# A change to a kernel

A Trainium2 kernel in Tile. Each change is traced through the code before it is run; then its result is given, and at the end why.

## The inputs

The reference program's inputs, by name, type and shape:

~~~text
L0_attn_x: float32 [1, 2048, 512]
L0_attn_w_qkv: float32 [512, 1536]
L0_attn_w_out: float32 [512, 512]
L0_attn_q_gain: float32 [16]
L0_ffn_gate_w: float32 [512, 8]
L0_ffn_w_gate: float32 [8, 512, 352]
L0_ffn_w_up: float32 [8, 512, 352]
L0_ffn_w_down: float32 [8, 352, 512]
L0_ffn_sw_gate: float32 [512, 704]
L0_ffn_sw_up: float32 [512, 704]
L0_ffn_sw_down: float32 [704, 512]
~~~

## The kernel

This version passes the check below. Parts that the changes do not touch are left out, as marked.

~~~python
from contextlib import ExitStack
import numpy as np
import concourse.bass as bass
import concourse.tile as tile
from concourse import mybir
from concourse.masks import make_causal_mask, make_identity
from concourse._compat import with_exitstack
F32 = mybir.dt.float32
AF = mybir.ActivationFunctionType
ALU = mybir.AluOpType
AX = mybir.AxisListType
PSUM = bass.MemoryType.PSUM
P = 128
S = 2048
DM = 512
NH = 16
HD = 32
NC = DM // P
QB = 512
NB = S // QB
NT = S // P
TPB = QB // P
NE = 8
HE = 352
EPS_QK = 1e-6
EPS_LN = 1e-5
MASKED = -1e30
GAIN_MAX = 40.0
def rope_table():
    half = HD // 2
    inv_freq = np.float32(10000.0) ** (-np.arange(half, dtype=np.float32) / np.float32(half))
    theta = np.arange(S, dtype=np.float32)[:, None] * inv_freq[None, :]
    return np.concatenate([np.cos(theta), np.sin(theta)], axis=1).astype(np.float32)
# ... lines 34 to 36 left out
):
    nc = tc.nc
    with (
        tc.tile_pool(name="fconst", bufs=1) as fc,
        tc.tile_pool(name="f1", bufs=1) as f1,
        tc.tile_pool(name="f2", bufs=2) as f2,
        tc.tile_pool(name="f3", bufs=3) as f3,
        tc.tile_pool(name="fps_s", bufs=2, space=PSUM) as ps_s,
        tc.tile_pool(name="fps_av", bufs=1, space=PSUM) as ps_av,
        tc.tile_pool(name="fps_m", bufs=3, space=PSUM) as ps_m,
    ):
        ones = fc.tile([P, 32], F32, name="ones")
        nc.gpsimd.memset(ones, 1.0)
        KV, Q, PR = 7, 4, 3
        taken = [0]
        def carve(n, c):
            taken[0] += n
            return mem[:, taken[0] - n : taken[0]].rearrange("p (c m) -> p c m", c=c)
# ... lines 55 to 63 left out
        def psum(name):
            if scores_idle[0]:
                lone[0] += 1
                if lone[0] % 7 in (3, 5):
                    lone[1] = ps_s.tile([P, 2, QB], F32, tag="s", name=name)
                    return lone[1][:, 0, :]
                if lone[0] % 7 in (4, 6):
                    return lone[1][:, 1, :]
            return ps_m.tile([P, QB], F32, tag="m", name=name)
        due = {}
        now = [0]
        def later(k, what):
            due.setdefault(now[0] + k, []).append(what)
        def x_transposed(t):
            def step():
                pst = psum(f"fps_xT{t}")
                for c in range(NC):
                    nc.tensor.transpose(pst[:, c * P : (c + 1) * P], xs[t][:, c * P : (c + 1) * P], ident)
                nc.scalar.copy(xT[:, t, :], pst)
            return [step]
# ... lines 84 to 87 left out
            def part(cs):
                if not ps:
                    ps.append(psum(f"fps_qkv{u}_{tl}")[:, 0 : 3 * P].rearrange("p (s m) -> p s m", s=3))
                for c in cs:
                    nc.tensor.matmul(
                        ps[0],
                        xT[:, t, c * P : (c + 1) * P],
                        wq_sb[c].rearrange("p (s m) -> p s m", s=3)[:, :, g * P : (g + 1) * P],
                        start=(c == 0),
                        stop=(c == NC - 1),
                    )
            def first():
                part((0, 1))
            def second():
                part((2, 3))
                nc.scalar.copy(qk_at[u % 2][:, tl, :].rearrange("p (s m) -> p s m", s=2), ps[0][:, 0:2, :])
                nc.scalar.copy(v_at[u % KV][:, tl, :], ps[0][:, 2, :])
                if tl == TPB - 1:
                    norm_rope(u)
            return [first, second]
        def norm_rope(u):
# ... lines 109 to 112 left out
            rn = small.tile([P, 2 * NH], F32, tag="rn", name=f"frn{u}")
# ... lines 114 to 122 left out
            def squares():
                nc.scalar.activation(sq, flat, AF.Square)
            def lengths():
                nc.vector.tensor_reduce(rn, sq.rearrange("p (h d) -> p h d", d=HD), AX.X, ALU.add)
            seed = []
            def roots():
                seed.append(inv_sqrt_seed(nc, small, rn, EPS_QK, f"frn{u}"))
            def scale():
                inv_sqrt_step(nc, small, rn, rn, EPS_QK, seed[0], f"frn{u}")
                gains4 = gain[:, 4 * g : 4 * g + 4].unsqueeze(1).to_broadcast([P, TPB, 4])
                nc.vector.tensor_tensor(rn4[:, :, 0, :], rn4[:, :, 0, :], gains4, ALU.mult)
                nc.vector.tensor_tensor(heads, heads, rn.unsqueeze(2).to_broadcast([P, 2 * NH, HD]), ALU.mult)
# ... lines 135 to 158 left out
        EARLY = 2
        def qk_transposed(u, s):
            def step():
                psr = psum(f"fps_qkT{u}_{s}")
                for tl in range(TPB):
                    nc.tensor.transpose(
                        psr[:, tl * P : (tl + 1) * P], qk_at[u % 2][:, tl, s * P : (s + 1) * P], ident
                    )
                dst = q_at[u % Q] if s == 0 else k_at[u % KV].rearrange("p t m -> p (t m)")
                if s == 0:
                    nc.vector.tensor_copy(dst, psr)
                else:
                    nc.scalar.copy(dst, psr)
                ready.add((u, s))
            return step
        res = {}
        def fetch(t):
            res[t] = f3.tile([P, DM], F32, tag="res", name=f"fres{t}")
            nc.sync.dma_start(res[t], x[0, t * P : (t + 1) * P, :])
        def project(t):
            ps = []
            def part(gs):
                if not ps:
                    ps.append(psum(f"fps_o{t}"))
                for g in gs:
                    nc.tensor.matmul(
                        ps[0], xs[t][:, g * P : (g + 1) * P], wo_sb[:, g, :], start=(g == 0), stop=(g == NC - 1)
                    )
            def first():
                part((0, 1))
            def second():
# ... lines 190 to 192 left out
                stats = small.tile([P, 6], F32, tag="ln_stats", name=f"fstats{t}")
                nc.vector.bn_stats(stats, r)
                mv = small.tile([P, 2], F32, tag="ln_mv", name=f"fmv{t}")
                nc.vector.bn_aggr(mv, stats)
                seed = []
                def normed():
                    rstd = small.tile([P, 1], F32, tag="ln_rstd", name=f"frstd{t}")
                    inv_sqrt_step(nc, small, rstd, mv[:, 1:2], EPS_LN, seed[0], f"fln{t}")
                    nc.vector.tensor_scalar(xs[t], r, mv[:, 0:1], rstd, ALU.subtract, ALU.mult)
                    nc.sync.dma_start(x1d[t * P : (t + 1) * P, :], xs[t])
                    shorts.append((now[0] + 1, gate_transposed(t), None))
                    if t + 2 < NT:
                        fetch(t + 2)
# ... lines 206 to 208 left out
        def gate_transposed(t):
            def step():
                psx = psum(f"fps_x1T{t}")
                for c in range(NC):
                    nc.tensor.transpose(psx[:, c * P : (c + 1) * P], xs[t][:, c * P : (c + 1) * P], ident)
                x1T = x1T_at[t]
                nc.scalar.copy(x1T, psx)
                x1T_done(t, x1T)
                shorts.insert(0, (now[0] + 1, gate(t, x1T), None))
            return step
        def gate(t, x1T):
            def step():
                pg = psum(f"fps_gate{t}")
                for c in range(NC):
                    nc.tensor.matmul(
                        pg[:, 0:NE], x1T[:, c * P : (c + 1) * P], gw[:, c, :], start=(c == 0), stop=(c == NC - 1)
                    )
                nc.vector.tensor_copy(logits[:, t, :], pg[:, 0:NE])
            return step
        units = [(g, b, kt) for g in range(NC) for b in range(NB) for kt in range(TPB * (b + 1))]
        NU = len(units)
# ... lines 230 to 233 left out
        def offset(n):
            g, b, kt = units[n]
            return max(0, kt * P - b * QB)
        pss = {}
        def scores(n):
# ... lines 239 to 241 left out
            pss[n] = [ps_s.tile([P, 2, QB], F32, tag="s", name=f"fps_s{n}_{j}") for j in range(2)]
# ... lines 243 to 251 left out
        def exps(n, j):
            off = offset(n)
            nc.scalar.activation(
                pr_at[n % PR][:, 2 * j : 2 * j + 2, off:], pss[n][j][:, :, off:], AF.Exp, bias=neg_gmax
            )
            if j == 1:
                del pss[n]
        def causal(n):
            g, b, kt = units[n]
            if kt >= b * TPB:
                off = offset(n)
                d = pr_at[n % PR][:, :, off : off + P]
                nc.gpsimd.affine_select(d, d, [[0, 4], [1, P]], ALU.is_ge, 0.0, base=0, channel_multiplier=-1)
        def sums(n):
# ... lines 266 to 270 left out
            if kt == 1:
                accs[g, b] = (
                    f2.tile([P, 3, QB], F32, tag="acc3", name=f"facc3_{g}_{b}"),
                    f2.tile([P, 1, QB], F32, tag="acc1", name=f"facc1_{g}_{b}"),
# ... lines 275 to 282 left out
        def values(n):
# ... lines 284 to 286 left out
            if kt == 0:
                avs[g, b] = ps_av.tile([P, QB], F32, tag="av", name=f"fps_av{g}_{b}")
# ... lines 289 to 296 left out
            if kt == TPB * b + TPB - 1:
                y = f2.tile([P, QB], F32, tag="y", name=f"fy{g}_{b}")
                nc.scalar.copy(y, avs.pop((g, b)))
                shorts.insert(0, (now[0] + 1, normalize(g, b, y), None))
        def normalize(g, b, y):
            def step():
                pm = psum(f"fps_sum{g}_{b}")
                for i in range(4):
                    acc = accs[g, b][i // 3]
                    nc.tensor.matmul(pm[32 * i : 32 * i + 32, :], ones, acc[:, i % 3, :], start=True, stop=True)
                del accs[g, b]
                rec = f1.tile([P, QB], F32, tag="rec", name=f"frec{g}_{b}")
                nc.scalar.activation(rec, pm, AF.Ln)
                nc.scalar.activation(rec, rec, AF.Exp, scale=-1.0)
                later(1, lambda: divide(rec, pm))
            def divide(rec, pm):
                nc.vector.tensor_tensor(pm, pm, rec, ALU.mult)
                nc.vector.scalar_tensor_tensor(rec, pm, -2.0, rec, ALU.add, ALU.mult)
                by_tile = lambda a: a.rearrange("p (t m) -> p t m", t=TPB)
                nc.vector.scalar_tensor_tensor(
                    xa[:, b * TPB : (b + 1) * TPB, g * P : (g + 1) * P], by_tile(y), -1.0, by_tile(rec), ALU.mult, ALU.mult
                )
                if g == NC - 1:
                    if b == 0:
                        fetch(0)
                        fetch(1)
                    queue.extend((None, project(b * TPB + tl)) for tl in range(TPB))
# ... lines 324 to 329 left out
        def may_start(u, n):
            if u is None:
                return True
            old = u - KV
            return (u < 2 or (u - 2, 1) in ready) and (old < 0 or n - 2 > last_of[old // NB * NB + NB - 1])
        def long_step(n):
            if not running:
                if not queue or not may_start(queue[0][0], n):
                    return False
                running.extend(queue.pop(0)[1])
            running.pop(0)()
            if not running and not read and (not queue or queue[0][0] is None):
                read.append(n)
                x_is_read()
            return True
        def short_step(n):
            for i, (at, step, u) in enumerate(shorts):
                if at <= n and (u is None or u < Q or n > last_of[u - Q]):
                    del shorts[i]
                    step()
                    return True
            return False
        with tc.manual_schedule():
            tiles = [(u, tl) for u in range(NB) for tl in range(TPB)]
            def tile_step(i):
                if i + 2 < NT:
                    x_transposed(i + 2)[0]()
                for step in qkv(*tiles[i]):
                    step()
# ... lines 359 to 372 left out
            while n < NU + 2 or queue or running or shorts or due:
# ... lines 374 to 387 left out
                if n < NT - EARLY * TPB:
                    tile_step(n + EARLY * TPB)
                else:
                    long_step(n)
                if 0 <= n - 2 < NU:
# ... lines 393 to 399 left out
EW = 2 * NC * HE + 3 * DM
NTILES = (2 * S + NE * (P - 1)) // P
I32 = mybir.dt.int32
def load_expert(nc, dst, g_src, u_src, d_src):
    n = NC * HE
    full = HE // P
    nc.sync.dma_start(dst[:, 0:n].rearrange("p (c h) -> p c h", c=NC), g_src.rearrange("(c p) h -> p c h", p=P))
    nc.sync.dma_start(dst[:, n : 2 * n].rearrange("p (c h) -> p c h", c=NC), u_src.rearrange("(c p) h -> p c h", p=P))
    d = dst[:, 2 * n :].rearrange("p (c m) -> p c m", c=3)
    nc.sync.dma_start(d[:, 0:full, :], d_src[0 : full * P, :].rearrange("(c p) m -> p c m", p=P))
    nc.sync.dma_start(d[0 : HE - full * P, full, :], d_src[full * P : HE, :])
def inv_sqrt(nc, pool, dst, src, eps, name):
    n = src.shape[-1]
    y = pool.tile([P, n], F32, tag=f"is_y{n}", name=f"{name}_y")
    w = pool.tile([P, n], F32, tag=f"is_w{n}", name=f"{name}_w")
    nc.vector.tensor_scalar(src, src, eps, None, ALU.add)
    nc.vector.tensor_scalar(y.bitcast(I32), src.bitcast(I32), -0.5, float(0x5F3759DF), ALU.mult, ALU.add)
    for i in range(3):
        nc.vector.tensor_tensor(w, src, y, ALU.mult)
        nc.vector.scalar_tensor_tensor(w, w, -0.5, y, ALU.mult, ALU.mult)
        nc.vector.scalar_tensor_tensor(dst if i == 2 else y, w, 1.5, y, ALU.add, ALU.mult)
def inv_sqrt_seed(nc, pool, src, eps, name):
    n = src.shape[-1]
    y = pool.tile([P, n], F32, tag=f"is_y{n}", name=f"{name}_y")
    nc.scalar.activation(y, src, AF.Ln, bias=eps)
    nc.scalar.activation(y, y, AF.Exp, scale=-0.5)
    return y
def inv_sqrt_step(nc, pool, dst, src, eps, y, name):
    n = src.shape[-1]
    w = pool.tile([P, n], F32, tag=f"is_w{n}", name=f"{name}_w")
    nc.vector.scalar_tensor_tensor(w, src, eps, y, ALU.add, ALU.mult)
    nc.vector.scalar_tensor_tensor(w, w, -0.5, y, ALU.mult, ALU.mult)
    nc.vector.scalar_tensor_tensor(dst, w, 1.5, y, ALU.add, ALU.mult)
def shared_parts(shared):
    full = 2 * HE // P * P
    cut = lambda lo, n, c: shared[:, lo : lo + n].rearrange("p (c h) -> p c h", c=c)
    n = NC * full
    return cut(0, n, NC), cut(n, n, NC), cut(2 * n, NC * P, NC), cut(2 * n + NC * P, (full // P + 1) * DM, full // P + 1)
def load_shared_expert(nc, shared, sw_gate, sw_up, sw_down):
    wg, wu, wm, wd = shared_parts(shared)
    full = 2 * HE // P * P
    half = P // 2
    by_chunk = lambda a: a.rearrange("(c p) h -> p c h", p=P)
    nc.sync.dma_start(wg, by_chunk(sw_gate[:, 0:full]))
    nc.sync.dma_start(wu, by_chunk(sw_up[:, 0:full]))
    nc.sync.dma_start(wm[:, :, 0:half], by_chunk(sw_gate[:, full:]))
    nc.sync.dma_start(wm[:, :, half:], by_chunk(sw_up[:, full:]))
    nc.sync.dma_start(wd[:, 0 : full // P, :], by_chunk(sw_down[0:full, :]))
    nc.sync.dma_start(wd[half:, full // P, :], sw_down[full:, :])
def gate_logits(tc, xs, gw, logits, ident, x1T_place, x1T_done):
    nc = tc.nc
    with tc.tile_pool(name="ps_gl", bufs=2, space=PSUM) as ps_gl:
        for t in range(NT):
            pst = ps_gl.tile([P, DM], F32, tag="x", name=f"ps_glT{t}")
            for c in range(NC):
                nc.tensor.transpose(pst[:, c * P : (c + 1) * P], xs[t][:, c * P : (c + 1) * P], ident)
            x1T = x1T_place(t)
            nc.scalar.copy(x1T, pst)
            x1T_done(t, x1T)
            pg = ps_gl.tile([P, NE], F32, tag="g", name=f"ps_gl{t}")
# ... lines 460 to 462 left out
def sparse_moe(tc, big, shared, xs, ident, logits, w_gate, w_up, w_down, x1d, x1Td, x1T_kept, idxd, yd, accd, out):
    nc = tc.nc
    NHC = (HE + P - 1) // P
    widths = [min(P, HE - c * P) for c in range(NHC)]
    with (
        tc.tile_pool(name="mconst", bufs=1) as mc,
        tc.tile_pool(name="m1", bufs=1) as m1,
        tc.tile_pool(name="m2", bufs=2) as m2,
        tc.tile_pool(name="m4", bufs=4) as m4,
        tc.tile_pool(name="m5", bufs=5) as m5,
        tc.tile_pool(name="ps_x", bufs=1, space=PSUM) as ps_x,
        tc.tile_pool(name="ps_gu", bufs=2, space=PSUM) as ps_gu,
        tc.tile_pool(name="ps_h", bufs=1, space=PSUM) as ps_h,
        tc.tile_pool(name="ps_d", bufs=2, space=PSUM) as ps_d,
    ):
        ones = mc.tile([P, P], F32, name="mones")
        nc.gpsimd.memset(ones, 1.0)
        lent_early = big[:, 5 * EW + NT // 2 * DM : 6 * EW]
        before = lent_early[:, 0:P]
        nc.gpsimd.affine_select(before, ones, [[1, P]], ALU.is_gt, 0.0, base=0, channel_multiplier=-1)
        rank = lent_early[:, P : 2 * P].rearrange("p (t e) -> p t e", t=NT)
        for e in range(NE):
            nc.gpsimd.memset(rank[:, :, e : e + 1], float(NE - e))
        table = mc.tile([P, NTILES], I32, name="table")
        nc.gpsimd.iota(table, [[P, NTILES]], base=0, channel_multiplier=0)
        tile_starts = mc.tile([P, NTILES], F32, name="tile_starts")
        nc.vector.tensor_copy(tile_starts, table)
        number = mc.tile([P, NT], I32, name="number")
        nc.gpsimd.iota(number, [[P, NT]], base=0, channel_multiplier=1)
        rows_of = mc.tile([P, NTILES], I32, name="rows_of")
        taken = [(NE - 1) * EW]
        def lent(n):
            taken[0] += n
            return big[:, taken[0] - n : taken[0]]
        CH = 6
        BT = 2
        W = BT * P
        def hidden(a):
            return a.rearrange("p (c m) -> p c m", c=CH)
        hid_lent = [hidden(lent(CH * W)) for _ in range(2)]
        spare = m1.tile([P, CH * W], F32, name="spare")
        def layer_norm(dst, src, name):
            stats = m2.tile([P, 6], F32, tag="ln_stats", name=f"stats{name}")
            nc.vector.bn_stats(stats, src)
            mv = m2.tile([P, 2], F32, tag="ln_mv", name=f"mv{name}")
            nc.vector.bn_aggr(mv, stats)
            rstd = m2.tile([P, 1], F32, tag="ln_rstd", name=f"rstd{name}")
            inv_sqrt(nc, m2, rstd, mv[:, 1:2], EPS_LN, f"ln{name}")
            nc.vector.tensor_scalar(dst, src, mv[:, 0:1], rstd, ALU.subtract, ALU.mult)
        def by_expert(name):
            return lent(NT * NE).rearrange("p (t e) -> p t e", t=NT)
        sc = by_expert("sc")
        def wide(a):
            return a.unsqueeze(2).to_broadcast([P, NT, NE])
        def reduced(src, op, name):
            r = mc.tile([P, NT], F32, name=name)
            nc.vector.tensor_reduce(r, src, AX.X, op)
            return r
        nc.vector.tensor_tensor(sc, logits, wide(reduced(logits, ALU.max, "lmax")), ALU.subtract)
        nc.scalar.activation(sc, sc, AF.Exp)
        rsum = mc.tile([P, NT], F32, name="rsum")
        nc.vector.reciprocal(rsum, reduced(sc, ALU.add, "lsum"))
        nc.vector.tensor_tensor(sc, sc, wide(rsum), ALU.mult)
        hots, tops = [], []
# ... lines 527 to 543 left out
        pc = ps_h.tile([P, 2, NE * NT], F32, tag="h", name="ps_count")
        def count():
            nc.tensor.matmul(pc[:, 0, :], before, flat, start=True, stop=True)
            nc.tensor.matmul(pc[:, 1, :], ones, flat, start=True, stop=True)
        slot_i = mc.tile([P, 2, NT], I32, name="slot_i")
        upto_flat = lent(NE * NT)
        slot_f, of_tile_f = (lent(2 * NT).rearrange("p (k t) -> p k t", k=2) for _ in range(2))
        def place():
            tot = sc.rearrange("p t e -> p (t e)")
            nc.vector.tensor_copy(tot, pc[:, 1, :])
            upto = upto_flat.rearrange("p (e t) -> p e t", e=NE)
            nc.vector.tensor_tensor_scan(
                upto_flat, chain.rearrange("p e t -> p (e t)"), tot, 0.0, ALU.mult, ALU.add
            )
            up_i = m1.tile([P, NE], I32, name="up_i")
            nc.vector.tensor_scalar(up_i, upto[:, :, NT - 1], float(P - 1), None, ALU.add)
            pos = upto
            nc.vector.tensor_tensor(upto_flat, pc[:, 0, :], upto_flat, ALU.add)
            nc.vector.tensor_tensor(upto_flat, upto_flat, tot, ALU.subtract)
            whole_i = m1.tile([P, NE], I32, name="whole_i")
            nc.vector.tensor_scalar(whole_i, up_i, 7, 7, ALU.arith_shift_right, ALU.logical_shift_left)
            whole = m1.tile([P, NE], F32, name="whole")
            nc.vector.tensor_copy(whole, whole_i)
            ends = m1.tile([P, NE], F32, name="ends")
            nc.vector.tensor_tensor_scan(ends, ones[:, 0:NE], whole, 0.0, ALU.mult, ALU.add)
            first = m1.tile([P, NE], F32, name="first_slot")
            nc.vector.tensor_tensor(first, ends, whole, ALU.subtract)
            nc.vector.tensor_tensor(pos, pos, first.unsqueeze(2).to_broadcast([P, NE, NT]), ALU.add)
            slot = slot_f
            for k in range(2):
                mine = chain
                nc.vector.tensor_tensor(mine, pos, by_e[k], ALU.mult)
                nc.vector.tensor_reduce(slot[:, k, :], mine.rearrange("p e t -> p t e"), AX.X, ALU.add)
            nc.vector.tensor_copy(slot_i, slot)
            of_tile = m1.tile([P, 2, NT], I32, name="of_tile")
            nc.vector.tensor_scalar(of_tile, slot_i, 7, None, ALU.arith_shift_right)
            nc.vector.tensor_copy(of_tile_f, of_tile)
            nc.vector.tensor_scalar(slot, slot, float(NTILES), None, ALU.mult)
            nc.vector.scalar_tensor_tensor(slot, of_tile_f, float(1 - P * NTILES), slot, ALU.mult, ALU.add)
            at = m1.tile([P, 2, NT], I32, name="slot_at")
            nc.vector.tensor_copy(at, slot)
            past = m5.tile([P, DM], F32, tag="row", name="past")[:, 0 : NTILES * (NE - 1)]
            past = past.rearrange("p (i e) -> p i e", i=NTILES)
            nc.vector.tensor_tensor(
                past,
                ends[:, 0 : NE - 1].unsqueeze(1).to_broadcast([P, NTILES, NE - 1]),
                tile_starts.unsqueeze(2).to_broadcast([P, NTILES, NE - 1]),
                ALU.is_le,
            )
            expert = tile_starts
            nc.vector.tensor_reduce(expert, past, AX.X, ALU.add)
            nc.vector.tensor_scalar(table, expert, float(EW), None, ALU.mult)
            stores = []
            for t in range(NT):
                for k in range(2):
                    store = nc.gpsimd.indirect_dma_start(
                        idxd,
                        bass.IndirectOffsetOnAxis(ap=at[:, k, t : t + 1], axis=0),
                        number[:, t : t + 1],
                        None,
                    )
                    for other in stores:
                        tc.declare_no_dep(store.ins, other.ins, reason="no two tokens have the same slot")
                    stores.append(store)
            nc.gpsimd.dma_start(rows_of, idxd.rearrange("(p i) o -> p (i o)", i=NTILES))
        def load_routed(e):
            load_expert(nc, big[:, e * EW : (e + 1) * EW], w_gate[e], w_up[e], w_down[e])
        HALF = NT // 2
        NBL = NT // BT
        wg, wu, wm, wd = shared_parts(shared)
        hids, held = {}, {}
        def block_of_x(b):
            if b < NBL // 2:
                a = x1T_kept[:, b * BT * DM : (b + 1) * BT * DM]
            else:
                n = b - NBL // 2
                a = spare[:, 0 : BT * DM] if n == 0 else big[:, (n - 1) * BT * DM : n * BT * DM]
            return a
        def read_block(b):
            n = b - NBL // 2
            nc.sync.dma_start(block_of_x(b), x1Td[:, n * BT * DM : (n + 1) * BT * DM])
        def hid_of(b):
            if b == NBL // 2 - 1:
                return hidden(spare[:, :])
            if b < NBL // 2:
                return hid_lent[b % 2]
            return hidden(big[:, (3 * BT * DM + b % 2 * CH * W) :][:, 0 : CH * W])
        def shared_up(b, j):
            x = block_of_x(b).rearrange("p (t c m) -> p t c m", t=BT, c=NC)
            hid = hid_of(b)
            name = f"s{b}_{j}"
            def product(tag, w, lo):
                ps = ps_gu.tile([P, W], F32, tag=tag, name=f"ps_{tag}{name}")
                for c in range(NC):
                    nc.tensor.matmul(
                        ps.rearrange("p (t m) -> p t m", t=BT),
                        w[:, c, lo : lo + P],
                        x[:, :, c, :],
                        start=(c == 0),
                        stop=(c == NC - 1),
                    )
                return ps
            if j < CH - 1:
                pg = product("g", wg, j * P)
                act = m2.tile([P, HE], F32, tag="h", name=f"act{name}")[:, 0:W]
                nc.scalar.activation(act, pg, AF.Silu)
                pu = product("u", wu, j * P)
                nc.vector.tensor_tensor(hid[:, j, :], pu, act, ALU.mult)
            else:
                half = P // 2
                pm = product("u", wm, 0)
                act = m2.tile([P, HE], F32, tag="h", name=f"act{name}")[:, 0:W]
                nc.scalar.activation(act[half:, :], pm[:half, :], AF.Silu)
                nc.vector.tensor_tensor(hid[half:, j, :], pm[half:, :], act[half:, :], ALU.mult)
        def shared_down(b, done):
            hid = hid_of(b)
            for tl in range(BT):
                t = b * BT + tl
                pd = ps_d.tile([P, DM], F32, tag="d", name=f"ps_ds{t}")
                for j in range(CH):
                    lo = 0 if j < CH - 1 else P // 2
                    nc.tensor.matmul(
                        pd,
                        hid[lo:, j, tl * P : (tl + 1) * P],
                        wd[lo:, j, :],
                        start=(j == 0),
                        stop=(j == CH - 1),
                    )
                done(t, pd)
        DIRECT = 2 * BT
        def row_of(t):
            if t < DIRECT:
                held[t] = xs[t]
            else:
                held[t] = m5.tile([P, DM], F32, tag="row", name=f"x1_{t}")
                nc.sync.dma_start(held[t], x1d[t * P : (t + 1) * P, :])
        def first_done(t, pd):
            x1 = held.pop(t)
            acc = m5.tile([P, DM], F32, tag="row", name=f"acc{t}") if t < DIRECT else x1
            nc.vector.tensor_tensor(acc, pd, x1, ALU.add)
            nc.sync.dma_start(accd[t * P : (t + 1) * P, :], acc)
        class Tile:
            pass
        def fetch(i):
            if i < NTILES:
                r = m5.tile([P, DM], F32, tag="row", name=f"rows{i}")
                nc.gpsimd.indirect_dma_start(
                    r, None, x1d, bass.IndirectOffsetOnAxis(ap=rows_of[:, i : i + 1], axis=0)
                )
                fetched[i] = r
        fetched = {}
        def transposed(i):
            src = fetched.pop(i)
            pst = ps_x.tile([P, NC, P], F32, tag="x", name=f"ps_xT{i}")
            for c in range(NC):
                nc.tensor.transpose(pst[:, c, :], src[:, c * P : (c + 1) * P], ident)
            xT = m2.tile([P, NC, P], F32, tag="xT", name=f"xT{i}")
            nc.any.tensor_copy(xT, pst)
            return xT
        def hidden_transposed(i, h):
            ph = ps_h.tile([P, NHC, P], F32, tag="h", name=f"ps_hT{i}")
            for c, w in enumerate(widths):
                nc.tensor.transpose(ph[:w, c, :], h[:, c * P : c * P + w], ident)
            hT = m2.tile([P, NHC, P], F32, tag="hT", name=f"hT{i}")
            nc.any.tensor_copy(hT[:, 0 : NHC - 1, :], ph[:, 0 : NHC - 1, :])
            nc.any.tensor_copy(hT[: widths[-1], NHC - 1, :], ph[: widths[-1], NHC - 1, :])
            return hT
        def down(i, hT, at_e):
            pd = ps_d.tile([P, DM], F32, tag="d", name=f"ps_dr{i}")
            for c, w in enumerate(widths):
                nc.tensor.matmul(
                    pd,
                    hT[:w, c, :],
                    big[:w, bass.ds(at_e + (2 * NC * HE + c * DM), DM)],
                    start=(c == 0),
                    stop=(c == NHC - 1),
                )
            y = m4.tile([P, DM], F32, tag="y", name=f"y{i}")
            nc.any.tensor_copy(y, pd)
            nc.sync.dma_start(yd[i * P : (i + 1) * P, :], y)
        def with_experts(t, acc):
            for k in range(2):
                y = m4.tile([P, DM], F32, tag="y", name=f"y{k}_{t}")
                nc.gpsimd.indirect_dma_start(
                    y, None, yd, bass.IndirectOffsetOnAxis(ap=slot_i[:, k, t : t + 1], axis=0)
                )
                nc.vector.scalar_tensor_tensor(acc, y, tops[k][:, t : t + 1], acc, ALU.mult, ALU.add)
        def finish(t, acc):
            layer_norm(acc, acc, t)
            nc.sync.dma_start(out[0, t * P : (t + 1) * P, :], acc)
        def read_rows(b):
            for t in range(b * BT, (b + 1) * BT):
                row_of(t)
            for t in range(b * BT - HALF, (b + 1) * BT - HALF):
                held[t] = m5.tile([P, DM], F32, tag="row", name=f"old{t}")
                nc.sync.dma_start(held[t], accd[t * P : (t + 1) * P, :])
        def early_rows(t):
            with_experts(t, held[t])
        def old_rows(t):
            acc = held.pop(t)
            with_experts(t, acc)
            finish(t, acc)
        def second_done(t, pd):
            acc = held.pop(t)
            nc.vector.tensor_tensor(acc, pd, acc, ALU.add)
            finish(t, acc)
        with tc.manual_schedule(engines={mybir.EngineType.PE, mybir.EngineType.SP}):
            loads = {(0, 0): 0, (0, 3): 1, (1, 0): 2, (1, 3): 3, (2, 0): 4, (2, 3): 6, (3, 1): 7, (3, 5): 5}
            for b in range(NBL // 2):
                for j in range(CH):
                    shared_up(b, j)
                    if j == 0:
                        if b > 0:
# ... lines 757 to 764 left out
            for i in range(3):
                fetch(i)
            xT = transposed(0)
            shared_down(NBL // 2 - 1, first_done)
            read_block(NBL // 2)
            prev = None
            for i in range(NTILES):
                fetch(i + 3)
                at_e = nc.tensor.value_load(table[0:1, i : i + 1], min_val=0, max_val=(NE - 1) * EW)
                gu = []
                for kind, at in (("g", 0), ("u", NC * HE)):
                    ps = ps_gu.tile([P, HE], F32, tag=kind, name=f"ps_{kind}r{i}")
                    for c in range(NC):
                        nc.tensor.matmul(
                            ps,
                            xT[:, c, :],
                            big[:, bass.ds(at_e + (at + c * HE), HE)],
                            start=(c == 0),
                            stop=(c == NC - 1),
                        )
                    if kind == "g":
                        h = m2.tile([P, HE], F32, tag="h", name=f"h{i}")
                        nc.scalar.activation(h, ps, AF.Silu)
                        if prev is not None:
                            hT = hidden_transposed(prev[0], prev[1])
                        if i + 1 < NTILES:
                            next_xT = transposed(i + 1)
                    else:
                        nc.vector.tensor_tensor(h, ps, h, ALU.mult)
                if prev is not None:
                    down(prev[0], hT, prev[2])
                prev = (i, h, at_e)
                xT = next_xT
            work = {}
            for b in range(NBL // 2, NBL):
                first = b * BT
                work[b] = [lambda t=first + k: early_rows(t) for k in range(BT)]
                work[b] += [lambda t=first - HALF + k: old_rows(t) for k in range(BT)]
            for b in range(NBL // 2, NBL):
                for j in range(CH):
                    shared_up(b, j)
                    if j == 0:
                        if b == NBL // 2:
                            hT = hidden_transposed(prev[0], prev[1])
                            down(prev[0], hT, prev[2])
                        else:
                            shared_down(b - 1, second_done)
                        read_rows(b)
                        if b + 1 < NBL:
                            read_block(b + 1)
                    elif work[b]:
                        work[b].pop(0)()
            shared_down(NBL - 1, second_done)
def general_attention(tc, mem, more, x1d, xs, wq_sb, wo_sb, gain, rope_sb, ident, pow_mh, layer_norm, small):
    nc = tc.nc
    with (
        tc.tile_pool(name="aconst2", bufs=1) as ac,
        tc.tile_pool(name="pp", bufs=6) as pp,
        tc.tile_pool(name="ps_s", bufs=5, space=PSUM) as ps_s,
        tc.tile_pool(name="ps_av", bufs=1, space=PSUM) as ps_av,
        tc.tile_pool(name="ps_m", bufs=2, space=PSUM) as ps_m,
    ):
        mask = ac.tile([P, P], F32, name="mask")
# ... lines 828 to 831 left out
        ] for i in range(2))
        def turn(at, n, t, w):
            return more[:, at + t % n * w : at + (t % n + 1) * w]
        sq_at = mem[:, 2 * NB * NC * QB : 2 * NB * NC * QB + 2 * DM]
        qks, qTs = {}, {}
        def qkv(t):
            b, tl = divmod(t, TPB)
            pst = ps_m.tile([P, QB], F32, tag="m", name=f"ps_xT{t}")
            for c in range(NC):
                nc.tensor.transpose(pst[:, c * P : (c + 1) * P], xs[t][:, c * P : (c + 1) * P], ident)
            xT = turn(0, 2, t, DM).rearrange("p (c m) -> p c m", c=NC)
            nc.vector.tensor_copy(xT.rearrange("p c m -> p (c m)"), pst)
            qk = turn(2 * DM, 2, t, 2 * DM)
            for s in range(3):
                psq = ps_m.tile([P, QB], F32, tag="m", name=f"ps_qkv{t}_{s}")
                for c in range(NC):
                    nc.tensor.matmul(
                        psq,
                        xT[:, c, :],
                        wq_sb[c][:, s * DM : (s + 1) * DM],
                        start=(c == 0),
                        stop=(c == NC - 1),
                    )
                dst = qk[:, s * DM : (s + 1) * DM] if s < 2 else vn[b][:, tl, :]
                nc.scalar.copy(dst, psq)
            sq = sq_at
            nc.gpsimd.tensor_tensor(sq, qk, qk, ALU.mult)
            rn = small.tile([P, 2 * NH], F32, tag="rn", name=f"rn{t}")
            nc.vector.tensor_reduce(rn, sq.rearrange("p (h d) -> p h d", d=HD), AX.X, ALU.add)
            nc.gpsimd.tensor_scalar(rn, rn, EPS_QK, None, ALU.add)
            nc.gpsimd.tensor_tensor(rn, rn, pow_mh, ALU.pow)
            nc.gpsimd.tensor_tensor(rn[:, 0:NH], rn[:, 0:NH], gain, ALU.mult)
# ... lines 864 to 880 left out
        def qk_transposed(t):
            b, tl = divmod(t, TPB)
            qk = qks.pop(t)
            qTs[t] = turn(6 * DM, 3, t, DM).rearrange("p (c m) -> p c m", c=NC)
            for s, dst in ((0, qTs[t]), (1, kT[b][:, :, tl * P : (tl + 1) * P])):
                psr = ps_m.tile([P, NC, P], F32, tag="m", name=f"ps_qkT{t}_{s}")
                for g in range(NC):
                    at = s * DM + g * P
                    nc.tensor.transpose(psr[:, g, :], qk[:, at : at + P], ident)
                nc.vector.tensor_copy(dst, psr)
        sums, yT, avs = {}, {}, {}
        def probabilities(t, g, i):
            b, tl = divmod(t, TPB)
            r = slice(32 * i, 32 * i + 32)
            if i == 0:
                sums[t, g] = small.tile([P, 4, NB], F32, tag="sums", name=f"sums{t}_{g}")
            mx = small.tile([P, NB], F32, tag="mx", name=f"mx{t}_{g}_{i}")
            st = []
            for j in range(b + 1):
                w = QB if j < b else (tl + 1) * P
                ps = ps_s.tile([P, QB], F32, tag="s", name=f"ps_s{t}_{g}_{i}_{j}")
# ... lines 902 to 911 left out
            if b > 0:
                nm = small.tile([P, 1], F32, tag="nm", name=f"nm{t}_{g}_{i}")
# ... lines 914 to 916 left out
            for j, (ps, w) in enumerate(st):
                e = pp.tile([P, QB], F32, tag="p", name=f"p{t}_{g}_{i}_{j}")
# ... lines 919 to 923 left out
        def values(t, g, i, pr):
            b, tl = divmod(t, TPB)
            h = 4 * g + i
            if i == 0:
                avs[t, g] = ps_av.tile([P, P], F32, tag="av", name=f"ps_av{t}_{g}")
            av = avs[t, g]
            for j, (e, w) in enumerate(pr):
                pm = ps_m.tile([P, QB], F32, tag="m", name=f"ps_pT{t}_{g}_{i}_{j}")
                for at in range(0, w, P):
                    nc.tensor.transpose(pm[:, at : at + P], e[:, at : at + P], ident)
                pT = pp.tile([P, QB], F32, tag="pT", name=f"pT{t}_{g}_{i}_{j}")
# ... lines 935 to 948 left out
            rec = small.tile([P, 4], F32, tag="rec", name=f"rec{t}_{g}")
# ... lines 950 to 954 left out
            wide = small.tile([P, 4, HD], F32, tag="wide", name=f"wide{t}_{g}")
            nc.gpsimd.tensor_copy(wide, rec.unsqueeze(2).to_broadcast([P, 4, HD]))
            pm = ps_m.tile([P, QB], F32, tag="m", name=f"ps_rec{t}_{g}")
            nc.tensor.transpose(pm[:, 0:P], wide.rearrange("p h d -> p (h d)"), ident)
            recT = small.tile([P, P], F32, tag="recT", name=f"recT{t}_{g}")
            nc.any.tensor_copy(recT, pm[:, 0:P])
            nc.vector.tensor_tensor(yT[t][:, g, :], avs.pop((t, g)), recT, ALU.mult)
        def project(t):
            y = yT.pop(t)
            po = ps_m.tile([P, QB], F32, tag="m", name=f"ps_o{t}")
            for c in range(NC):
                nc.tensor.matmul(po, y[:, c, :], wo_sb[:, c, :], start=(c == 0), stop=(c == NC - 1))
            nc.vector.tensor_tensor(xs[t], po, xs[t], ALU.add)
            layer_norm(xs[t], xs[t])
            nc.sync.dma_start(x1d[t * P : (t + 1) * P, :], xs[t])
# ... lines 970 to 973 left out
        last = None
# ... lines 975 to 1006 left out
):
    nc = tc.nc
    const = ctx.enter_context(tc.tile_pool(name="const", bufs=1))
    small = ctx.enter_context(tc.tile_pool(name="small", bufs=4))
    nc.scalar.preload_act_table_set("natural_log_exp_and_others")
    ident = const.tile([P, P], F32, name="ident")
    make_identity(nc, ident)
    pow_mh = const.tile([P, 32], F32, name="pow_mh")
    nc.gpsimd.memset(pow_mh, -0.5)
    big = const.tile([P, NE * EW], F32, name="big")
    shared = const.tile([P, 2 * EW], F32, name="shared")
    gw = const.tile([P, NC, NE], F32, name="gw")
    logits = const.tile([P, NT, NE], F32, name="logits")
    taken = [NE * EW]
    def carve(n):
        taken[0] -= n
        return big[:, taken[0] : taken[0] + n]
    xa = carve(NT * DM).rearrange("p (t m) -> p t m", t=NT)
    xs = [xa[:, t, :] for t in range(NT)]
    dram = ctx.enter_context(tc.tile_pool(name="dram", bufs=1, space=bass.MemoryType.DRAM))
    x1d = dram.tile([S, DM], F32, name="x1d")
    x1Td = dram.tile([P, NT // 2 * DM], F32, name="x1Td")
    idxd = dram.tile([NTILES * P, 1], I32, name="idxd")
    yd = dram.tile([NTILES * P, DM], F32, name="yd")
    accd = dram.tile([S // 2, DM], F32, name="accd")
    x1T_kept = big[:, 5 * EW : 5 * EW + NT // 2 * DM]
    def x1T_done(t, a):
        n = t - NT // 2
        if n >= 0:
            nc.sync.dma_start(x1Td[:, n * DM : (n + 1) * DM], a)
    def layer_norm(dst, src):
        stats = small.tile([P, 6], F32, tag="ln_stats", name="ln_stats")
        nc.vector.bn_stats(stats, src)
        mv = small.tile([P, 2], F32, tag="ln_mv", name="ln_mv")
        nc.vector.bn_aggr(mv, stats)
        rstd = small.tile([P, 1], F32, tag="ln_rstd", name="ln_rstd")
        nc.gpsimd.tensor_scalar(rstd, mv[:, 1:2], EPS_LN, None, ALU.add)
        nc.gpsimd.tensor_tensor(rstd, rstd, pow_mh[:, 0:1], ALU.pow)
        nc.vector.tensor_scalar(dst, src, mv[:, 0:1], rstd, ALU.subtract, ALU.mult)
    def load_shared():
        load_shared_expert(nc, shared, sw_gate, sw_up, sw_down)
    with tc.tile_pool(name="aconst", bufs=1) as ac, tc.tile_pool(name="asmall", bufs=3) as asmall:
        gain = ac.tile([P, NH], F32, name="gain")
        nc.sync.dma_start(gain, q_gain.partition_broadcast(P))
        wq_sb = [carve(3 * DM) for _ in range(NC)]
        def load_x(b):
            for t in range(b * TPB, (b + 1) * TPB):
                nc.sync.dma_start(xs[t], x[0, t * P : (t + 1) * P, :])
        def load_w(g):
            cols = slice(g * P, (g + 1) * P)
            for c in range(NC):
                nc.sync.dma_start(
                    wq_sb[c].rearrange("p (s m) -> p s m", s=3)[:, :, cols],
                    w_qkv[c * P : (c + 1) * P, :].rearrange("p (s m) -> p s m", s=3)[:, :, cols],
                )
# ... lines 1062 to 1066 left out
        rope_sb = ac.tile([P, NT, HD], F32, name="rope_sb")
# ... lines 1068 to 1075 left out
        zero = ac.tile([P, NTILES], I32, name="zero")
# ... lines 1077 to 1079 left out
        gabs = ac.tile([P, NH], F32, name="gabs")
        nc.vector.scalar_tensor_tensor(gabs, gain, -1.0, gain, ALU.mult, ALU.max)
        neg_gmax = ac.tile([P, 1], F32, name="neg_gmax")
        nc.vector.tensor_reduce(neg_gmax, gabs, AX.X, ALU.max, negate=True)
        small_gain = ac.tile([P, 1], F32, name="small_gain")
        nc.vector.tensor_scalar(small_gain, neg_gmax, -GAIN_MAX, None, ALU.is_ge)
        choice = ac.tile([P, 1], mybir.dt.int32, name="choice")
# ... lines 1087 to 1099 left out
            def x1T_place(t):
                n = t if t < NT // 2 else t % 4
                return (x1T_kept if t < NT // 2 else mem)[:, n * DM : (n + 1) * DM]
            gate_logits(tc, xs, gw, logits, ident, x1T_place, x1T_done)
    sparse_moe(tc, big, shared, xs, ident, logits, w_gate, w_up, w_down, x1d, x1Td, x1T_kept, idxd, yd, accd, out)
_INS = [
# ... lines 1106 to 1117 left out
_OUTS = [((1, S, DM), "float32")]
def kernel(**inputs):
# ... lines 1120 to 1128 left out
    for name, a in given.items():
        arrays[f"in_{name}_dram"] = a
        args.append(
            nc.dram_tensor(f"in_{name}_dram", a.shape, _mybir.dt.from_np(a.dtype), kind="ExternalInput").ap()
        )
    for i, (shape, dtype) in enumerate(_OUTS):
        dt = _mybir.dt.from_np(_np.dtype(dtype))
        args.append(nc.dram_tensor(f"out_{i}_dram", shape, dt, kind="ExternalOutput").ap())
# ... lines 1137 to 1142 left out
~~~

## The check

Each version is built for the chip and then run in the instruction-level simulator with its race detector on. The run must end, and the outputs must be finite and agree with the reference within bounds. A version can fail by a data race, a semaphore race, a deadlock, NaN or inf, wrong values, a read of memory that it has not written, or a refusal by the build. The simulator fills memory that was never written with NaN and refuses most reads of bytes that still belong to an earlier tile. Tile gives a tile its slot at its first write; tiles of one tag take their slots in the order in which the code first writes them, while other ready work may be reordered; a deadlock over slots is found when the kernel is built.

## Change 1, to the kernel above

~~~diff
--- before.py
+++ after.py
@@ -399,6 +399,7 @@
                 n += 1
 EW = 2 * NC * HE + 3 * DM
 NTILES = (2 * S + NE * (P - 1)) // P
+USUAL = 2 * S // P + NE // 2
 I32 = mybir.dt.int32
 def load_expert(nc, dst, g_src, u_src, d_src):
     n = NC * HE
@@ -546,6 +547,8 @@
             nc.tensor.matmul(pc[:, 0, :], before, flat, start=True, stop=True)
             nc.tensor.matmul(pc[:, 1, :], ones, flat, start=True, stop=True)
         slot_i = mc.tile([P, 2, NT], I32, name="slot_i")
+        many_i = mc.tile([P, 1], I32, name="many_i")
+        more = many_i[0:1, 0:1]
         upto_flat = lent(NE * NT)
         slot_f, of_tile_f = (lent(2 * NT).rearrange("p (k t) -> p k t", k=2) for _ in range(2))
         def place():
@@ -569,6 +572,9 @@
             first = m1.tile([P, NE], F32, name="first_slot")
             nc.vector.tensor_tensor(first, ends, whole, ALU.subtract)
             nc.vector.tensor_tensor(pos, pos, first.unsqueeze(2).to_broadcast([P, NE, NT]), ALU.add)
+            many = m1.tile([P, 1], F32, name="many")
+            nc.vector.tensor_scalar(many, ends[:, NE - 1 : NE], float(USUAL * P), None, ALU.is_gt)
+            nc.vector.tensor_copy(many_i, many)
             slot = slot_f
             for k in range(2):
                 mine = chain
@@ -685,12 +691,9 @@
         class Tile:
             pass
         def fetch(i):
-            if i < NTILES:
-                r = m5.tile([P, DM], F32, tag="row", name=f"rows{i}")
-                nc.gpsimd.indirect_dma_start(
-                    r, None, x1d, bass.IndirectOffsetOnAxis(ap=rows_of[:, i : i + 1], axis=0)
-                )
-                fetched[i] = r
+            r = m5.tile([P, DM], F32, tag="row", name=f"rows{i}")
+            nc.gpsimd.indirect_dma_start(r, None, x1d, bass.IndirectOffsetOnAxis(ap=rows_of[:, i : i + 1], axis=0))
+            fetched[i] = r
         fetched = {}
         def transposed(i):
             src = fetched.pop(i)
@@ -747,7 +750,8 @@
             acc = held.pop(t)
             nc.vector.tensor_tensor(acc, pd, acc, ALU.add)
             finish(t, acc)
-        with tc.manual_schedule(engines={mybir.EngineType.PE, mybir.EngineType.SP}):
+        in_order = lambda: tc.manual_schedule(engines={mybir.EngineType.PE, mybir.EngineType.SP})
+        with in_order():
             loads = {(0, 0): 0, (0, 3): 1, (1, 0): 2, (1, 3): 3, (2, 0): 4, (2, 3): 6, (3, 1): 7, (3, 5): 5}
             for b in range(NBL // 2):
                 for j in range(CH):
@@ -767,34 +771,45 @@
             xT = transposed(0)
             shared_down(NBL // 2 - 1, first_done)
             read_block(NBL // 2)
-            prev = None
-            for i in range(NTILES):
-                fetch(i + 3)
-                at_e = nc.tensor.value_load(table[0:1, i : i + 1], min_val=0, max_val=(NE - 1) * EW)
-                gu = []
-                for kind, at in (("g", 0), ("u", NC * HE)):
-                    ps = ps_gu.tile([P, HE], F32, tag=kind, name=f"ps_{kind}r{i}")
-                    for c in range(NC):
-                        nc.tensor.matmul(
-                            ps,
-                            xT[:, c, :],
-                            big[:, bass.ds(at_e + (at + c * HE), HE)],
-                            start=(c == 0),
-                            stop=(c == NC - 1),
-                        )
-                    if kind == "g":
-                        h = m2.tile([P, HE], F32, tag="h", name=f"h{i}")
-                        nc.scalar.activation(h, ps, AF.Silu)
-                        if prev is not None:
-                            hT = hidden_transposed(prev[0], prev[1])
-                        if i + 1 < NTILES:
-                            next_xT = transposed(i + 1)
-                    else:
-                        nc.vector.tensor_tensor(h, ps, h, ALU.mult)
-                if prev is not None:
-                    down(prev[0], hT, prev[2])
-                prev = (i, h, at_e)
-                xT = next_xT
+            def routed(todo, first_xT):
+                prev, xT = None, first_xT
+                for i in todo:
+                    if i + 3 in todo:
+                        fetch(i + 3)
+                    at_e = nc.tensor.value_load(table[0:1, i : i + 1], min_val=0, max_val=(NE - 1) * EW)
+                    for kind, at in (("g", 0), ("u", NC * HE)):
+                        ps = ps_gu.tile([P, HE], F32, tag=kind, name=f"ps_{kind}r{i}")
+                        for c in range(NC):
+                            nc.tensor.matmul(
+                                ps,
+                                xT[:, c, :],
+                                big[:, bass.ds(at_e + (at + c * HE), HE)],
+                                start=(c == 0),
+                                stop=(c == NC - 1),
+                            )
+                        if kind == "g":
+                            h = m2.tile([P, HE], F32, tag="h", name=f"h{i}")
+                            nc.scalar.activation(h, ps, AF.Silu)
+                            if prev is not None:
+                                hT = hidden_transposed(prev[0], prev[1])
+                            if i + 1 in todo:
+                                next_xT = transposed(i + 1)
+                        else:
+                            nc.vector.tensor_tensor(h, ps, h, ALU.mult)
+                    if prev is not None:
+                        down(prev[0], hT, prev[2])
+                    prev = (i, h, at_e)
+                    xT = next_xT
+                return prev
+            prev = routed(range(USUAL), xT)
+        needed = nc.values_load(more, min_val=0, max_val=1, skip_runtime_bounds_check_because="it is a comparison")
+        with tc.If(needed > 0), in_order():
+            for i in range(USUAL, NTILES):
+                fetch(i)
+            last = routed(range(USUAL, NTILES), transposed(USUAL))
+            hT = hidden_transposed(last[0], last[1])
+            down(last[0], hT, last[2])
+        with in_order():
             work = {}
             for b in range(NBL // 2, NBL):
                 first = b * BT
~~~

### Trace

1. The diff, hunk by hunk.
   - `USUAL = 2 * S // P + NE // 2` is a new constant.
   - `many_i` ([P,1] I32, pool mconst) and `more = many_i[0:1, 0:1]` are new.
   - In `place()`, `many` ([P,1] F32, pool m1) is a comparison on `ends`, copied to `many_i`.
   - `fetch` loses its bound test.
   - `manual_schedule` becomes the factory `in_order`.
   - The expert loop becomes `routed(todo, first_xT)`, run over `range(USUAL)`. A second run over `range(USUAL, NTILES)` sits inside `tc.If(needed > 0)`. The tail is in a third block. Tags touched: row, xT, h, hT, y, PSUM x, g, u, h, d; also `big`, `yd` and PE registers.

2. Numbers. NTILES = (4096 + 8·127)//128 = 5112//128 = 39. USUAL = 32 + 4 = 36. The optional tiles are 36, 37 and 38.

3. Is the condition right? `whole` is each expert's count rounded up to 128, and the scan makes `ends` its running sum. So `ends[:, 7]` is the padded total of used slots. `is_gt` against 36·128 = 4608 gives 1 exactly when some used slot is 4608 or more. With 0, every slot lies in tiles 0 to 35, and the gathers through `slot_i` touch only rows of `yd` below 4608. Rows 4608 to 4991 stay unwritten and no index names them. The comparison reads `ends` after its scan, and nothing printed later overwrites `ends`.

4. New operands. `tensor_scalar` takes an F32 [P,1] SBUF slice and an immediate on VectorE; the copy converts exact 0.0 or 1.0 to int32. `many_i` is written in `place()` and first read by `values_load`. The call to `place()` is in left-out lines, but the indirect fetches of `rows_of`, which `place()` also fills, come earlier in the code than `values_load`. The name `more` shadows nothing printed in `sparse_moe`. No printed line shows `skip_runtime_bounds_check_because` used elsewhere.

5. Space. `big` 8·4352·4 = 139264 and `shared` 34816 make 174080. ident, pow_mh, gw and logits add 512+128+128+512 = 1280. m5 10240, m4 8192, spare 6144, m2 xT/hT/h 2·(2048+1536+1408) = 9984: 209920. With 32-byte padding, the printed mconst tiles add about 1376, small m1 tiles 416, m2 statistics 320, and `small`'s three layer-norm tags 384: 212416. The Trainium skill gives about 208 KiB usable. That leaves about 400, less whatever lines 527 to 543 allocate. The change adds two tiles of 32 bytes, 64 in all. The total cannot be finished; a refusal needs over about 350 bytes in the left-out part, so some risk remains.

6. First run. Before it, `fetch(0..2)` and `transposed(0)`. At i = 0, `fetch(3)`; at i = 32, `fetch(35)`; at i = 33, 36 is not in `range(36)`, so no fetch. Each `transposed(i + 1)` pops an entry that exists: the last is 35 at i = 34. At i = 35 no transpose is made and `xT = next_xT` only rebinds an old object. It returns prev = (35, h35, at_e35), with `down(34)` done and h35 still to be read.

7. Second run. `fetch(36)`, `fetch(37)`, `fetch(38)` take three of five row slots; earlier row tiles have had their last readers in code order. `transposed(36)` pops 36. i = 36 makes xT37, i = 37 makes xT38, i = 38 none. `i + 3 in todo` is false each time, so no tile is fetched twice. After it `last` = 38 is transposed and sent down inside the If, so the block leaves no half-done tile.

8. Does h35, held across the If, starve tag h of its two slots? h35 occupies slot B; its readers come after the If. h36 takes A. h37's first write is the Silu at i = 37, while h36 still waits for `hidden_transposed(36)`. On PE the order is g37 matmuls, transposes of h36, transposes for xT38, u37 matmuls. The transposes of h36 need h36's multiply, and PSUM tag h, whose previous user was copied out; neither needs h37. So they run, A is released, and the Silu for h37 proceeds. The g tag has two banks, so g37 can wait meanwhile. h38 repeats this after h37's transposes. `last` is transposed at the end, freeing A. After the If, `act` of `shared_up(4, 0)` takes A, and only then does PE transpose h35. One slot suffices: overlap is lost, no cycle forms.

9. The other tags in the If. xT: xT36 lives until u36, xT37 is the second, xT38 follows u36. PSUM x, h and d are each consumed within the block. y has four slots, each freed by its store. The PSUM pools are unchanged at 1+4+1+2 = 8 banks.

10. Does anything overwrite the weights that the delayed `down(35)` reads? Before it the tail runs `shared_up(4, 0)`, which writes `hid_of(4)[:, 0, :]` = big columns 3072 to 3327. Those lie in expert 0's down weights (2816 to 4351). Formerly the delayed tile was 38; now it is 35. Expert 0 for tile 35 would need `ends[0]` above 4480. A token picks an expert once at most, so expert 0 has at most 2048 rows, hence `ends[0]` ≤ 2048 and tile 35 starts at 4480. Its expert is at least 1. `read_block(5)` writes columns 0 to 1023 only after `down(35)` in code order, and Tile's access history orders that.

11. The If against that same region: tiles 36 to 38 read `big` before the tail in code, and Tile treats the If as one unit before the tail. Writes by the tail therefore follow. The stores to `yd` cover distinct rows, and the gathers in `early_rows` follow all of them.

12. Register `at_e35` is loaded on PE before the branch and used after it. Inside, `value_load` makes other values. Register allocation below Tile owns liveness; no printed line rewrites that value.

13. Untaken branch: h35, its `down` and the tail do not refer to anything made in the If; `hT` is reassigned in the tail before use. `last`, `hT` in the If are used only there.

14. Weighing. The riskiest new access is h35 kept across the If with only two h slots; it is closed by `hidden_transposed(prev[0], prev[1])` for 36, queued on PE without dependence on h37. Next come the tight SBUF total and the branch's handling by the builder. No fault follows from the printed lines, so the forecast is a pass.

Verdict before the run: it passes the check (chance of passing: 76 in 100).

### Result

The version deadlocked.

~~~text
DeadlockException: Deadlock detected!
Tile h36_19007 (needed by I-18971, BassTileConditionalBlock from kernel.py::806) is waiting for a slot of tag 'h' of pool 'm2' (bufs=2); only 1 of that tag's slots is held (by h35_18941), but this control-flow block can't start until as many are free as its body uses.
If the tiles on a line above must be live at the same time, raise bufs= for their tag or give some of them another tag.
  line 1152, in kernel: with _tile.TileContext(nc) as tc:
~~~

## Trying a fix

Tile h36, needed by the conditional block, waits for tag "h" of pool "m2", which has two slots, while h35 holds one. `routed(range(USUAL), xT)` returns prev for tile 35, and h35's last reader, `hidden_transposed(prev[0], prev[1])`, stands in the tail after the If. The body writes h36, h37 and h38, so it uses both slots and needs both free at entry. h35 is freed only after the block: a cycle. The delayed reader was harmless until `with tc.If(needed > 0), in_order():` came between. The repair here reads h35 before the If. A third h slot costs 1408 bytes, more than the roughly 400 at most left by step 5. Ending every `routed` run with its own transpose and `down` supplies that in one place, for both runs.

~~~diff
--- before.py
+++ after.py
@@ -801,13 +801,12 @@
                     prev = (i, h, at_e)
                     xT = next_xT
-                return prev
-            prev = routed(range(USUAL), xT)
+                hT = hidden_transposed(prev[0], prev[1])
+                down(prev[0], hT, prev[2])
+            routed(range(USUAL), xT)
         needed = nc.values_load(more, min_val=0, max_val=1, skip_runtime_bounds_check_because="it is a comparison")
         with tc.If(needed > 0), in_order():
             for i in range(USUAL, NTILES):
                 fetch(i)
-            last = routed(range(USUAL, NTILES), transposed(USUAL))
-            hT = hidden_transposed(last[0], last[1])
-            down(last[0], hT, last[2])
+            routed(range(USUAL, NTILES), transposed(USUAL))
         with in_order():
             work = {}
@@ -820,8 +819,5 @@
                     shared_up(b, j)
                     if j == 0:
-                        if b == NBL // 2:
-                            hT = hidden_transposed(prev[0], prev[1])
-                            down(prev[0], hT, prev[2])
-                        else:
+                        if b > NBL // 2:
                             shared_down(b - 1, second_done)
                         read_rows(b)
~~~

Every h, hT, xT, row, y and PSUM tile of the first run now has its last reader before the If, so all slots of the body's tags can be free at entry. The body needs three of five rows and three of four y slots, and otherwise reuses slots in turn. No space is added, and `down(35)` reads `big` before the tail writes it. The remaining risks are an allocation in left-out lines and a fault in the branch or its register load that the deadlock hid. Chance of passing: 77 in 100.

The patched version passed the check.

The run confirms that the patch cures the fault: the build gets past the slots, and the check passes (the patched version was not run on a chip). It does not show whether the branch was taken. The patch gives up having `shared_up(NBL // 2, 0)` in PE order between tile 35's last matmuls and the transposes of h35. The two calls could equally stand after `routed(range(USUAL), xT)`, inside the first block.

## Why change 1 failed

The deciding rule is the one the message states, taken for the tiles that the body first writes: a control-flow block starts only when each of their tags has as many free slots as those tiles use. A tile that is live across the block and not used in it therefore counts against the whole body, even if the body could reuse one slot in turn. In the earlier kernel no block stood between the last `h` and its reader; slots were granted one by one along the loop and the tail.

On a chip. The build stops while the instructions are being ordered, so no program exists and nothing reaches a chip.

The trace in hindsight. Step 8 went wrong. It asked the right question, whether h35 held across the If starves tag `h`, and answered "One slot suffices: overlap is lost, no cycle forms." It released and refilled slot A inside the body tile by tile, as in straight-line code. It assumed, without checking, that slots are granted singly inside a conditional. Step 14 repeated the same false answer for the access it had named the riskiest.

Step 11 already said that Tile treats the If as one unit, but used this only to order accesses to memory. Applied to slots, a unit has to find its slots before it starts.

Step 7's "the block leaves no half-done tile" is true of the If, but the first `routed` call does leave one, h35. Step 13 saw that h35 is used after the If and drew nothing from it about its slot.

To carry over. When part of a software-pipelined loop moves into a `tc.If`, list the tiles live across the block that its body does not use and, for each of their tags, check that bufs minus the held slots covers what the body uses as a whole, not tile by tile.
